# Two-layer network: convolution, state-space scan, gated linear attention and switch-routed experts

A Trainium2 kernel in raw Bass, and a series of changes to it. Each change is traced through the code, then its result is given.

The kernel walks 16 units of two batches each through two pipelined loops built by `units`, in which the engines' bodies between them work on units `u`, `u - 1` and `u - 2` in one step. The first loop does convolution, layer normalisation and the state scan. The second does the first expert layer, gated linear attention built up in levels over `near_ps` and `far_ps`, and the switch routing, whose rows Pool scatters to `slots` by indirect DMA. A last loop over 16 experts loads the rows, multiplies them and scatters the results into `out`. Engines run independently and are ordered only by counting semaphores in `s`, with most waits computed from the unit or expert number.

## The inputs

The reference program's inputs, by name, type and shape:

~~~text
x: float32 [32, 250, 64]
L0_tok_W0: float32 [128, 256]
L0_tok_b0: float32 [128]
L0_tok_W1: float32 [128, 512]
L0_tok_b1: float32 [128]
L0_tok_W2: float32 [128, 1024]
L0_tok_b2: float32 [128]
L0_tok_pos: float32 [1, 250, 128]
L0_attn_A_real: float32 [64]
L0_attn_A_imag: float32 [64]
L0_attn_B_mat: float32 [64, 128]
L0_attn_C_mat: float32 [128, 64]
L0_attn_D_vec: float32 [128]
L0_ffn_Wg: float32 [128, 16]
L0_ffn_bg: float32 [16]
L0_ffn_We: float32 [16, 128, 128]
L0_ffn_be: float32 [16, 128]
L1_attn_Wq: float32 [128, 128]
L1_attn_bq: float32 [128]
L1_attn_Wk: float32 [128, 128]
L1_attn_bk: float32 [128]
L1_attn_Wv: float32 [128, 128]
L1_attn_bv: float32 [128]
L1_attn_Wa: float32 [128, 128]
L1_attn_ba: float32 [128]
L1_ffn_switch_w: float32 [16, 128]
L1_ffn_switch_b: float32 [16]
L1_ffn_expert_w: float32 [16, 128, 128]
L1_ffn_expert_b: float32 [16, 128]
~~~

## The kernel

This version passes the check below. Parts that the changes do not touch are left out, as marked.

~~~python
from contextlib import ExitStack
import concourse.bass as bass
from concourse import mybir
ALU = mybir.AluOpType
ACT = mybir.ActivationFunctionType
AX_X = mybir.AxisListType.X
F32 = mybir.dt.float32
BF16 = mybir.dt.bfloat16
I32 = mybir.dt.int32
P = 128
B = 32
S_IN = 250
D_IN = 64
PATCH = 16
L = S_IN - PATCH + 1
BU = 2
W = BU * L
U = B // BU
NTOK = B * L
TAPS = PATCH // 2
XT = S_IN - 1
N_STATE = 64
E = 16
LN_EPS = 1e-5
ATTN_EPS = 1e-6
TILE = 128
TPB = 2
LP = TPB * TILE
NT = BU * TPB
RT = 94
RM = W // RT
CAP = int(1.2 * NTOK / E)
ET = 113
EM = -(-CAP // ET)
REGION = ET * EM
ROW = 2 * P + 2
NOWHERE = 1.0e6
DT = 0.01
DAMP_MIN = 0.0005
LN_EXP = "natural_log_exp_and_others"
WB_IN = 16 * 9
PADS = 2 * 4 + 2
R_STEPS = 15
LEVELS = [1, 2, 4, 8, 16]
CONSTS = [("ident", P), ("center", P), ("mean", P), ("ones", P), ("upper", P), ("diag32", 32)] + \
    [(f"level{s}", 32) for s in LEVELS] + [("first_wins", E), ("slot_base", E), ("expert_id", E), ("token", RM)]
C_OFF = {}
C_W = 0
# ... lines 49 to 51 left out
def kernel_body(nc, ins, slots, out):
    ctx = ExitStack()
    with ctx:
        def sb(name, shape, dt=F32):
            return ctx.enter_context(nc.sbuf_tensor(name, shape, dt))
        def pb(name, n=1):
            return ctx.enter_context(nc.psum_tensor(name, [P, n, 512], F32))
        def sem(name):
            return ctx.enter_context(nc.semaphore(name))
        cst = sb("cst", [P, C_W])
        def const(name):
            a, b = C_OFF[name]
            return cst[:, a:b]
# ... lines 65 to 105 left out
        u3 = sb("u3", [P, BU, LP])
        q = [sb(f"q{i}", [P, BU, LP]) for i in range(2)]
        k = [sb(f"k{i}", [P, BU, LP]) for i in range(2)]
        a = [sb(f"a{i}", [P, BU, LP]) for i in range(2)]
        v = [sb(f"v{i}", [P, NT, P + 1]) for i in range(2)]
        qs = sb("qs", [P, BU * LP])
        prod = {n: sb(f"prod{n}", [P, BU * LP // n]) for n in (2, 4, 8, 16, 32, 64)}
        near = sb("near", [P, NT, 32])
        attn = sb("attn", [P, BU, 3, P])
        den = sb("den", [P, BU, TPB])
        rden = sb("rden", [P, BU, TPB])
        mixed = sb("mixed", [P, NT, P])
        h3 = [sb(f"h3_{i}", [P, W]) for i in range(2)]
        u4 = sb("u4", [P, W])
        wswitch = sb("wswitch", [P, E])
        bswitch = sb("bswitch", [RT, E])
        upper_bf = sb("upper_bf", [RT, RT], BF16)
        ones_bf = sb("ones_bf", [RT, RT], BF16)
        r1 = {n: sb(f"r_{n}", [RT, RM, E]) for n in "logit shifted exps first cand rank ranked based".split()}
        onehot = sb("onehot", [RT, RM, E], BF16)
        r0 = {n: sb(f"r0_{n}", [RT, RM]) for n in "top best total prob rank base over slotf tok".split()}
        slot = [sb(f"slot{i}", [RT, RM], I32) for i in range(2)]
        seen = sb("seen", [RT, E])
        pay = [sb(f"pay{i}", [RT, RM, ROW]) for i in range(2)]
        plain = [sb(f"plain{i}", [RT, RM, P]) for i in range(2)]
        turn = sb("turn", [1, 2])
        empty = sb("empty", [ET, EM, ROW])
        wexp = sb("wexp", [P, E, P])
        bexp = sb("bexp", [ET, E, P])
        rows = [sb(f"rows{i}", [ET, EM, ROW]) for i in range(2)]
        ut = sb("ut", [P, EM, ET])
        res = [sb(f"res{i}", [ET, EM, P]) for i in range(2)]
        where = [sb(f"where{i}", [ET, EM], I32) for i in range(2)]
        pair = [pb(f"pair{i}", 2) for i in range(4)]
        psH, psC, psV, psB, psY, psC2, psV2, psM = [p[:, i, :] for p in pair for i in range(2)]
        bk = [p[:, i, :] for p in pair for i in range(2)]
        near_ps, far_ps, route_ps = pair[1], pair[2], pair[3]
        names = """cst_in weights_in ssm_in_dma conv_w x0 x1 conv_done h0 cen1 sq1 var1 std1 rstd1 u1_ready bu vin_ready
            scan_done state_ready y1 dterm h1 cen2 sq2_ready var2 std2_ready rstd2_ready u2_ready msum_ready
            dve_setup tables eps_ready
            wb_in empty_ready turn_ready prefilled route_bf pads_ready gate_pe gate_dve gate_act pick_ready
            wsel0 wsel1 ffn_y ffn_done h2 cen3 sq3 var3 ln3 rstd3 u3_ready q_mm k_mm a_mm v_mm q_ready k_ready a_ready v_ready
            qs_ready lv1 lv2 lv4 lv8 lv16 lv32 lv64 lv128 upd masked near_placed far_placed cross_placed
            av den_ready rden_ready mixed_ready mixed_T h3
            cen4 sq4 var4 ln4 rstd4 u4_ready r_dve ranks_read r_shifted exps_ready onehot_ready prob_ready
            u4T hT pay_u pay_h slot_ready plain_ready plain_out0 plain_out1 sent0 sent1
            rows0 rows1 rowsT ut_ready expert_y res_mm res_ready where_ready done0 done1""".split()
        s = {n: sem(n) for n in names}
        def units(eng, body, depth):
            peel = depth + depth % 2
            for u in range(peel):
                body(u, u % 2)
            with eng.Fori(peel // 2, U // 2) as k:
                body(2 * k, 0)
                body(2 * k + 1, 1)
            for u in range(U, U + depth):
                body(u, u % 2)
        def live(u, k=0):
            return not isinstance(u, int) or 0 <= u - k < U
        def need(eng, name, value):
            if not isinstance(value, int) or value > 0:
                eng.wait_ge(s[name], value)
        def dma_slot(eng, name, u, par):
            each = 16 * (RM if name == "sent" else 1)
            eng.wait_ge(s[f"{name}{par}"], u // 2 * each if isinstance(u, int) else (u - par) * (each // 2))
        def seg(t, u):
            return t[:, bass.ds(u * W, W)]
        def two(ap):
            return ap.rearrange("p (b t) -> p b t", b=BU)
        def near_at(n):
            bank, c = (0, n * P) if n < 2 else ((n + 1) % 2, 0)
            return near_ps[:, bank, c:c + P]
        block = ctx.enter_context(nc.Block())
        @block.sync
        def _(sp):
# ... lines 181 to 185 left out
            def load_x(k, par):
                u = 2 * k + par
                need(sp, "conv_done", u - 1)
                sp.dma_start(xin[par][:, :, :], ins["x2"][:, bass.ds(u * BU, BU), :]).then_inc(s[f"x{par}"], 16)
# ... lines 190 to 192 left out
            for dst, name in ((wg, "wg"), (gate_b, "bg"), (be0, "be"), (bv, "bv"), (wswitch, "wswitch"),
                              (bswitch, "bswitch")):
                sp.dma_start(dst[:, :], ins[name]).then_inc(s["wb_in"], 16)
            sp.dma_start(wqkav[:, :, :], ins["wqkav"]).then_inc(s["wb_in"], 16)
            sp.dma_start(wexp[:, :, :], ins["wexp"]).then_inc(s["wb_in"], 16)
            sp.dma_start(bexp[:, :, :], ins["bexp"]).then_inc(s["wb_in"], 16)
            sp.dma_start(ssm_in[:, :], ins["ssm_in"]).then_inc(s["ssm_in_dma"], 16)
            sp.dma_start(ssm_out[:, :], ins["ssm_out"]).then_inc(s["ssm_in_dma"], 16)
# ... lines 201 to 203 left out
            def load_expert(k, par):
                u = 2 * k + par
                need(sp, "ffn_y", u - 1)
                for b in range(BU):
                    e = sp.value_load(pick[0:1, bass.ds(u * BU + b, 1)], min_val=0, max_val=E - 1)
                    sp.dma_start(wsel[par][:, b, :], ins["we"][bass.ds(e, 1), :, :].rearrange("e d o -> (e d) o"))\
                      .then_inc(s[f"wsel{par}"], 16)
            def store_plain(k, par):
                u = 2 * k + par
                need(sp, "plain_ready", u + 1)
                sp.dma_start(out[bass.ds(u * W, W), :].rearrange("(m p) f -> p m f", p=RT), plain[par][:, :, :])\
                  .then_inc(s[f"plain_out{par}"], 16)
            sp.wait_ge(s["pick_ready"], 1)
            load_expert(0, 0)
            load_expert(0, 1)
# ... lines 219 to 228 left out
            def load_rows(t, par):
                e = 2 * t + par
                need(sp, "res_ready", e - 1)
                need(sp, "where_ready", e - 1)
                sp.dma_start(rows[par][:, :, :], slots[bass.ds(e * REGION, REGION), :].rearrange("(p m) c -> p m c", m=EM))\
                  .then_inc(s[f"rows{par}"], 16)
            load_rows(0, 0)
            load_rows(0, 1)
            with sp.Fori(1, E // 2) as t:
                load_rows(t, 0)
                load_rows(t, 1)
        @block.gpsimd
        def _(pool):
            pool.memset(empty[:, :, :], 0.0).then_inc(s["empty_ready"], 1)
            pool.wait_ge(s["empty_ready"], 1)
            pool.memset(empty[:, :, ROW - 1:ROW], NOWHERE).then_inc(s["empty_ready"], 1)
            for t in q + k:
                pool.memset(t[:, :, L:LP], 0.0).then_inc(s["pads_ready"], 1)
            for t in a:
                pool.memset(t[:, :, L:LP], 1.0).then_inc(s["pads_ready"], 1)
            for t in v:
                pool.memset(t[:, :, P:P + 1], 1.0).then_inc(s["pads_ready"], 1)
            pool.memset(u3[:, :, L:LP], 0.0).then_inc(s["pads_ready"], 1)
            pool.memset(attn[:, :, :, :], 0.0).then_inc(s["pads_ready"], 1)
            pool.wait_ge(s["pads_ready"], PADS)
            pool.memset(turn[:, :], 0.0).then_inc(s["turn_ready"], 1)
            pool.wait_ge(s["turn_ready"], 1)
            def gate_dmas(n):
                need(pool, "turn_ready", n + 1)
                pool.tensor_tensor(turn[:, 0:1], turn[:, 1:2], turn[:, 1:2], ALU.add).then_inc(s["turn_ready"], 1)
            def body(u, par):
                y = u - 2
                if live(y):
                    need(pool, "slot_ready", y + 1)
                    need(pool, "plain_ready", y + 1)
                    gate_dmas(y)
                    for m in range(RM):
                        pool.indirect_dma_start(
                            out=slots, out_offset=bass.IndirectOffsetOnAxis(ap=slot[par][:, m:m + 1], axis=0),
                            in_=pay[par][:, m, :], in_offset=None, bounds_check=E * REGION - 1, oob_is_err=False)\
                            .then_inc(s[f"sent{par}"], 16)
            pool.wait_ge(s["prefilled"], 16 * E)
            units(pool, body, 2)
            def scatter(t, par):
                e = 2 * t + par
                need(pool, "res_ready", e + 1)
                need(pool, "where_ready", e + 1)
                gate_dmas(U + e)
                for m in range(EM):
                    pool.indirect_dma_start(
                        out=out, out_offset=bass.IndirectOffsetOnAxis(ap=where[par][:, m:m + 1], axis=0),
                        in_=res[par][:, m, :], in_offset=None, bounds_check=NTOK - 1, oob_is_err=False)\
                        .then_inc(s[f"done{par}"], 16)
            for par in range(2):
                pool.wait_ge(s[f"plain_out{par}"], 16 * U // 2)
            with pool.Fori(0, E // 2) as t:
                scatter(t, 0)
                scatter(t, 1)
            for par in range(2):
                pool.wait_ge(s[f"done{par}"], 16 * EM * E // 2)
        @block.tensor
        def _(pe):
            pe.wait_ge(s["conv_w"], 1)
            def x_wait(u, par):
                if isinstance(u, int):
                    pe.wait_ge(s[f"x{par}"], 16 * (u // 2 + 1))
                else:
                    pe.wait_ge(s[f"x{par}"], (u - par) * 8 + 16)
            def conv(u, par, a, b):
                for j in range(a, b):
                    mm = pe.matmul(psH[:, 0:W], wconv[:, j, :], xin[par][:, :, 2 * j:2 * j + L],
                                   start=(j == 0), stop=(j == TAPS - 1))
                if b == TAPS:
                    mm.then_inc(s["conv_done"], 1)
            def body(u, par):
                v, y = u - 1, u - 2
                if live(y):
                    need(pe, "state_ready", y + 1)
                    need(pe, "h1", y)
                    pe.matmul(psY[:, 0:W], ssm_out[:, :], state[:, :], start=True, stop=True).then_inc(s["y1"], 1)
                if live(u):
                    x_wait(u, par)
                    need(pe, "h0", u)
                    conv(u, par, 0, 2)
                if live(v):
                    need(pe, "h0", v + 1)
                    need(pe, "u1_ready", v)
                    pe.matmul(psC[:, 0:W], const("center"), seg(h, v), start=True, stop=True).then_inc(s["cen1"], 1)
                if live(y):
                    need(pe, "h1", y + 1)
                    need(pe, "u2_ready", y)
                    pe.matmul(psC2[:, 0:W], const("center"), seg(h, y), start=True, stop=True).then_inc(s["cen2"], 1)
                if live(u):
                    conv(u, par, 2, 4)
                if live(v):
                    need(pe, "sq1", v + 1)
                    need(pe, "std1", v)
                    pe.matmul(psV[:, 0:W], const("mean"), sq[:, :], start=True, stop=True).then_inc(s["var1"], 1)
                if live(y):
                    need(pe, "sq2_ready", y + 1)
                    need(pe, "std2_ready", y)
                    pe.matmul(psV2[:, 0:W], const("mean"), sq2[:, :], start=True, stop=True).then_inc(s["var2"], 1)
                if live(u):
                    conv(u, par, 4, 6)
                if live(v):
                    need(pe, "u1_ready", v + 1)
                    need(pe, "vin_ready", v)
                    pe.matmul(psB[:, 0:W], ssm_in[:, :], u1[:, :], start=True, stop=True).then_inc(s["bu"], 1)
                if live(u):
                    conv(u, par, 6, 8)
# ... lines 339 to 341 left out
            gps = bk[0]
            pe.wait_ge(s["wb_in"], WB_IN)
            pe.wait_ge(s["msum_ready"], U)
            pe.wait_ge(s["h0"], U)
            pe.wait_ge(s["vin_ready"], U)
            pe.wait_ge(s["h1"], U)
            pe.matmul(gps[0:B, 0:E], msum[:, :], wg[:, :], start=True, stop=True).then_inc(s["gate_pe"], 1)
            pe.wait_ge(s["gate_dve"], 2)
            pe.matmul(bk[1][0:E, 0:B], gs[:, 3 * E:4 * E], const("ident")[0:B, 0:B], start=True, stop=True)
            pe.matmul(bk[2][0:1, 0:B], pick_f[:, :], const("ident")[0:B, 0:B], start=True, stop=True)\
              .then_inc(s["gate_pe"], 1)
            pe.wait_ge(s["gate_dve"], 3)
            pe.matmul(bk[3][:, 0:B], const("ones")[0:E, :], gT[:, :], start=True, stop=True)
            pe.matmul(bk[4][:, 0:B], be0[:, :], gT[:, :], start=True, stop=True).then_inc(s["gate_pe"], 1)
            pe.wait_ge(s["gate_dve"], 4)
            pe.wait_ge(s["pads_ready"], PADS)
            pe.wait_ge(s["route_bf"], 2)
            def near_level(n, kk, qq):
                for m in range(NT):
                    for g in range(4):
                        at = m * TILE + 32 * g
                        mm = pe.matmul(near_at(n)[32 * g:32 * g + 32, m * 32:m * 32 + 32],
                                       kk[:, at:at + 32], qq[:, at:at + 32], start=True, stop=True)
                return mm
            def far_level(kk, size):
                for m in range(NT):
                    for at in range(0, TILE, 2 * size):
                        c = m * TILE + at
                        mm = pe.matmul(far_ps[at:at + size, 0, c + size:c + 2 * size], kk[:, c:c + size],
                                       qs[:, c + size:c + 2 * size], start=True, stop=True)
                return mm
            def body(u, par):
                v_, y = u - 1, u - 2
                vp = 1 - par
                kf = k[vp][:, :, :].rearrange("p b t -> p (b t)")
                qf = q[vp][:, :, :].rearrange("p b t -> p (b t)")
                if live(v_):
                    need(pe, "qs_ready", v_ + 1)
                    need(pe, "k_ready", v_ + 1)
                    need(pe, "q_ready", v_ + 1)
                    need(pe, "mixed_ready", v_)
                    near_level(0, kf, qf)
                    near_level(1, kf, qs).then_inc(s["lv1"], 1)
                if live(u):
                    if isinstance(u, int):
                        pe.wait_ge(s[f"wsel{par}"], 32 * (u // 2 + 1))
                    else:
                        pe.wait_ge(s[f"wsel{par}"], (u - par) * 16 + 32)
                    need(pe, "a_ready", u)
                    for b in range(BU):
                        mm = pe.matmul(bk[0][:, b * L:(b + 1) * L], wsel[par][:, b, :],
                                       u2[:, bass.ds(u * W + b * L, L)], start=True, stop=True)
                    mm.then_inc(s["ffn_y"], 1)
                for n, size in enumerate((2, 4, 8, 16)):
                    if live(v_):
                        need(pe, "upd", v_ * 7 + n + 1)
                        if n > 0:
                            need(pe, "masked", v_ * 6 + n + 1)
                        near_level(n + 2, kf, qs).then_inc(s[f"lv{size}"], 1)
                    if size == 2 and live(y):
                        need(pe, "h3", y + 1)
                        need(pe, "plain_ready", y)
                        pe.matmul(bk[6][:, 0:W], const("center"), h3[par][:, :], start=True, stop=True).then_inc(s["cen4"], 1)
                    if size == 4 and live(u):
                        need(pe, "h2", u + 1)
                        need(pe, "v_ready", u)
                        pe.matmul(bk[1][:, 0:W], const("center"), seg(h, u), start=True, stop=True).then_inc(s["cen3"], 1)
                    if size == 8 and live(y):
                        need(pe, "sq4", y + 1)
                        pe.matmul(bk[7][:, 0:W], const("mean"), sq2[:, :], start=True, stop=True).then_inc(s["var4"], 1)
                    if size == 16 and live(u):
                        need(pe, "sq3", u + 1)
                        need(pe, "ffn_done", u + 1)
                        pe.matmul(bk[0][:, 0:W], const("mean"), sq[:, :], start=True, stop=True).then_inc(s["var3"], 1)
                if live(v_):
                    need(pe, "upd", v_ * 7 + 5)
                    need(pe, "h3", v_)
                    far_level(kf, 32).then_inc(s["lv32"], 1)
                if live(y):
                    need(pe, "u4_ready", y + 1)
# ... lines 422 to 429 left out
                if live(v_):
                    need(pe, "upd", v_ * 7 + 6)
                    far_level(kf, 64).then_inc(s["lv64"], 1)
                if live(u):
                    need(pe, "u3_ready", u + 1)
# ... lines 435 to 437 left out
                if live(v_):
                    need(pe, "upd", v_ * 7 + 7)
                    for b in range(BU):
                        mm = pe.matmul(far_ps[:, 1, b * P:(b + 1) * P], kf[:, b * LP:b * LP + TILE],
                                       qs[:, b * LP + TILE:(b + 1) * LP], start=True, stop=True)
                    mm.then_inc(s["lv128"], 1)
                if live(u):
                    need(pe, "q_ready", u + 1)
# ... lines 446 to 464 left out
                if live(v_):
                    need(pe, "near_placed", v_ * 4 + 4)
                    need(pe, "far_placed", v_ * 3 + 3)
                    need(pe, "cross_placed", v_ + 1)
                    need(pe, "v_ready", v_ + 1)
                    for b in range(BU):
                        pe.matmul(near_ps[:, b, 0:P + 1], attn[:, b, 0, :], v[vp][:, b * TPB, :], start=True, stop=True)
                        pe.matmul(near_ps[:, b, P + 1:2 * P + 2], attn[:, b, 1, :], v[vp][:, b * TPB, :],
                                  start=True, stop=False)
                        mm = pe.matmul(near_ps[:, b, P + 1:2 * P + 2], attn[:, b, 2, :], v[vp][:, b * TPB + 1, :],
                                       start=False, stop=True)
                    mm.then_inc(s["av"], 1)
                    need(pe, "mixed_ready", v_ + 1)
                    for m in range(NT):
# ... lines 479 to 509 left out
        def _(act):
            def body(u, par):
                v, y = u - 1, u - 2
                if live(v):
                    need(act, "cen1", v + 1)
                    need(act, "var1", v)
                    act.activation(sq[:, :], psC[:, 0:W], ACT.Square).then_inc(s["sq1"], 1)
                if live(y):
                    need(act, "cen2", y + 1)
                    need(act, "var2", y)
                    act.activation(sq2[:, :], psC2[:, 0:W], ACT.Square).then_inc(s["sq2_ready"], 1)
                if live(v):
                    need(act, "var1", v + 1)
                    need(act, "rstd1", v)
                    act.activation(std[:, :], psV[:, 0:W], ACT.Ln, bias=eps[:, :]).then_inc(s["std1"], 1)
                    need(act, "std1", v + 1)
                    need(act, "u1_ready", v)
                    act.activation(rstd[:, :], std[:, :], ACT.Exp, scale=-0.5).then_inc(s["rstd1"], 1)
                if live(y):
                    need(act, "var2", y + 1)
                    need(act, "rstd2_ready", y)
                    act.activation(std2[:, :], psV2[:, 0:W], ACT.Ln, bias=eps[:, :]).then_inc(s["std2_ready"], 1)
                    need(act, "std2_ready", y + 1)
                    need(act, "u2_ready", y)
                    act.activation(rstd2[:, :], std2[:, :], ACT.Exp, scale=-0.5).then_inc(s["rstd2_ready"], 1)
            act.wait_ge(s["empty_ready"], 2)
            for e in range(E):
                act.dma_start(slots[e * REGION:(e + 1) * REGION, :].rearrange("(p m) c -> p m c", m=EM), empty[:, :, :])\
                   .then_inc(s["prefilled"], 16)
            act.wait_ge(s["eps_ready"], 1)
            act.wait_ge(s["tables"], 1)
            act.activation(tab[:, 12:13], tab[:, 11:12], ACT.Sqrt).then_inc(s["tables"], 1)
            act.preload_act_table_set(LN_EXP)
            units(act, body, 2)
            act.wait_ge(s["gate_dve"], 1)
            act.activation(gs[:, 2 * E:3 * E], gs[:, E:2 * E], ACT.Exp).then_inc(s["gate_act"], 1)
            act.wait_ge(s["gate_dve"], 4)
            act.wait_ge(s["pads_ready"], PADS)
            def body(u, par):
                v_, y = u - 1, u - 2
# ... lines 550 to 559 left out
                    need(act, "var4", y)
                    act.activation(sq2[:, :], bk[6][:, 0:W], ACT.Square).then_inc(s["sq4"], 1)
                if live(u):
                    need(act, "cen3", u + 1)
                    need(act, "var3", u)
                    act.activation(sq[:, :], bk[1][:, 0:W], ACT.Square).then_inc(s["sq3"], 1)
                act.preload_act_table_set(LN_EXP)
                if live(y):
                    need(act, "var4", y + 1)
                    act.activation(std2[:, :], bk[7][:, 0:W], ACT.Ln, bias=eps[:, :]).then_inc(s["ln4"], 1)
                    need(act, "ln4", y + 1)
                    need(act, "u4_ready", y)
                    act.activation(rstd2[:, :], std2[:, :], ACT.Exp, scale=-0.5).then_inc(s["rstd4"], 1)
                if live(u):
                    need(act, "var3", u + 1)
                    act.activation(std[:, :], bk[0][:, 0:W], ACT.Ln, bias=eps[:, :]).then_inc(s["ln3"], 1)
                    need(act, "ln3", u + 1)
                    need(act, "u3_ready", u)
                    act.activation(rstd[:, :], std[:, :], ACT.Exp, scale=-0.5).then_inc(s["rstd3"], 1)
                if live(y):
                    need(act, "r_shifted", y + 1)
                    act.activation(r1["exps"][:, :, :], r1["shifted"][:, :, :], ACT.Exp).then_inc(s["exps_ready"], 1)
                if live(v_):
                    need(act, "av", v_)
                    need(act, "lv64", v_ + 1)
                    need(act, "masked", v_ * 6 + 6)
                    for g in range(4):
                        act.copy(attn[32 * g:32 * g + 32, :, 0:3:2, 32 * g:32 * g + 32],
                                 near[32 * g:32 * g + 32, :, :].rearrange("p (b t) c -> p b t c", b=BU))\
                           .then_inc(s["near_placed"], 1)
                    for lo, n in ((0, 32), (64, 32), (0, 64)):
                        act.copy(attn[lo:lo + n, :, 0:3:2, lo + n:lo + 2 * n],
                                 far_ps[lo:lo + n, 0, :].rearrange("p (b t c) -> p b t c", b=BU, t=TPB)
                                 [:, :, :, lo + n:lo + 2 * n]).then_inc(s["far_placed"], 1)
                if live(u):
                    need(act, "q_mm", u + 1)
                    act.activation(q[par][:, :, 0:L], two(bk[0][:, 0:W]), ACT.Relu, bias=cols[:, 6:7]).then_inc(s["q_ready"], 1)
                    need(act, "k_mm", u + 1)
                    act.activation(k[par][:, :, 0:L], two(bk[1][:, 0:W]), ACT.Relu, bias=cols[:, 7:8]).then_inc(s["k_ready"], 1)
                if live(v_):
                    need(act, "lv128", v_ + 1)
                    act.copy(attn[:, :, 1, :], far_ps[:, 1, 0:BU * P].rearrange("p (b c) -> p b c", b=BU))\
                       .then_inc(s["cross_placed"], 1)
                if live(y):
                    need(act, "u4T", y + 1)
                    need(act, "prob_ready", y + 1)
                    if live(y, 2):
                        dma_slot(act, "sent", y, par)
                    for m in range(RM):
                        src = bk[6][0:RT, m * P:(m + 1) * P] if m < 4 else bk[7][0:RT, 384:512]
                        act.activation(pay[par][:, m, 0:P], src, ACT.Copy, scale=r0["prob"][:, m:m + 1])\
                           .then_inc(s["pay_u"], 1)
                if live(u):
                    need(act, "a_mm", u + 1)
                    act.activation(a[par][:, :, 0:L], two(bk[0][:, 0:W]), ACT.Sigmoid, bias=cols[:, 8:9]).then_inc(s["a_ready"], 1)
                if live(y):
                    need(act, "hT", y + 1)
                    act.copy(pay[par][:, 0:4, P:2 * P], bk[6][0:RT, :].rearrange("p (m f) -> p m f", m=4))\
                       .then_inc(s["pay_h"], 1)
                    need(act, "ranks_read", y + 1)
                    act.copy(pay[par][:, 4, P:2 * P], bk[7][0:RT, 384:512]).then_inc(s["pay_h"], 1)
            units(act, body, 2)
            def turn_rows(t, par):
                e = 2 * t + par
                need(act, "rowsT", e + 1)
                need(act, "expert_y", e)
                act.copy(ut[:, 0:4, :], pair[0][:, 0, 0:4 * ET].rearrange("p (m r) -> p m r", m=4))
                act.copy(ut[:, 4, :], pair[0][:, 1, 0:ET]).then_inc(s["ut_ready"], 1)
            turn_rows(0, 0)
            turn_rows(0, 1)
# ... lines 630 to 633 left out
        def _(dve):
            steps = [0]
            def then(ins):
                steps[0] += 1
                ins.then_inc(s["dve_setup"], 1)
                dve.wait_ge(s["dve_setup"], steps[0])
# ... lines 640 to 705 left out
            dve.wait_ge(s["cst_in"], 16)
            dve.tensor_copy(upper_bf[:, :], const("upper")[0:RT, 0:RT]).then_inc(s["route_bf"], 1)
            dve.memset(ones_bf[:, :], 1.0).then_inc(s["route_bf"], 1)
            def over_batches(ap):
                return ap.rearrange("p (a t) -> p a t", a=1).to_broadcast([P, BU, L])
            def body(u, par):
                v, y = u - 1, u - 2
                if live(y):
                    need(dve, "y1", y + 1)
                    need(dve, "dterm", y + 1)
                    dve.tensor_tensor(seg(h, y), seg(h, y), psY[:, 0:W], ALU.add).then_inc(s["h1"], 1)
                if live(v):
                    need(dve, "rstd1", v + 1)
                    need(dve, "bu", v)
                    need(dve, "dterm", v)
                    dve.tensor_tensor(u1[:, :], psC[:, 0:W], rstd[:, :], ALU.mult).then_inc(s["u1_ready"], 1)
                if live(v):
                    need(dve, "bu", v + 1)
                    need(dve, "scan_done", v)
                    dve.tensor_tensor(two(vin[:, :]), two(psB[:, 0:W]), over_batches(tin[:, :]),
                                      ALU.mult).then_inc(s["vin_ready"], 1)
                if live(y):
                    need(dve, "rstd2_ready", y + 1)
                    dve.tensor_tensor(seg(u2, y), psC2[:, 0:W], rstd2[:, :], ALU.mult).then_inc(s["u2_ready"], 1)
                if live(v):
                    need(dve, "vin_ready", v + 1)
                    need(dve, "state_ready", v)
                    need(dve, "y1", v)
                    dve.tensor_tensor_scan(state[:, :], decay[:, :, :].rearrange("p b t -> p (b t)"), vin[:, :], 0.0,
                                           ALU.mult, ALU.add).then_inc(s["scan_done"], 1)
                    need(dve, "u1_ready", v + 1)
                    dve.scalar_tensor_tensor(seg(h, v), u1[:, :], cols[:, 5:6], seg(h, v), ALU.mult,
                                             ALU.add).then_inc(s["dterm"], 1)
                if live(y):
                    need(dve, "u2_ready", y + 1)
                    dve.tensor_reduce(msum[:, bass.ds(y * BU, BU)], two(seg(u2, y)), AX_X, ALU.add)\
                       .then_inc(s["msum_ready"], 1)
                if live(v):
                    need(dve, "scan_done", v + 1)
                    dve.tensor_tensor(two(state[:, :]), two(state[:, :]), over_batches(tout[:, :]),
                                      ALU.mult).then_inc(s["state_ready"], 1)
                if live(u):
                    need(dve, "conv_done", u + 1)
                    dve.scalar_tensor_tensor(two(seg(h, u)), two(psH[:, 0:W]), 1.0 / 3.0, over_batches(posb[:, :]),
                                             ALU.mult, ALU.add).then_inc(s["h0"], 1)
            units(dve, body, 2)
            def chain(ins, name):
                ins.then_inc(s[name], 1)
            g = lambda i: gs[:, i * E:(i + 1) * E]
            g1 = lambda i: gs[:, 7 * E + i:7 * E + i + 1]
            dve.wait_ge(s["wb_in"], WB_IN)
            dve.wait_ge(s["gate_pe"], 1)
            then(stt(g(0), bk[0][0:B, 0:E], 1.0 / L, gate_b[:, :], ALU.mult, ALU.add))
            then(dve.tensor_reduce(g1(0), g(0), AX_X, ALU.max))
            ts(g(1), g(0), g1(0), None, ALU.subtract).then_inc(s["gate_dve"], 1)
            then(ts(g(4), g(0), g1(0), None, ALU.is_equal))
            then(tt(g(4), g(4), const("first_wins")[0:B, :], ALU.mult))
            then(dve.tensor_reduce(g1(1), g(4), AX_X, ALU.max))
            then(ts(g(4), g(4), g1(1), None, ALU.is_equal))
            dve.wait_ge(s["gate_act"], 1)
            then(dve.tensor_reduce(g1(2), g(2), AX_X, ALU.add))
            then(dve.reciprocal(g1(3), g1(2)))
            then(ts(g(3), g(4), g1(3), None, ALU.mult))
            then(tt(g(5), g(4), const("expert_id")[0:B, :], ALU.mult))
            dve.tensor_reduce(pick_f[:, :], g(5), AX_X, ALU.add).then_inc(s["gate_dve"], 1)
            dve.wait_ge(s["gate_pe"], 2)
            dve.tensor_copy(pick[:, :], bk[2][0:1, 0:B]).then_inc(s["pick_ready"], 1)
            dve.tensor_copy(gT[:, :], bk[1][0:E, 0:B]).then_inc(s["gate_dve"], 1)
            dve.wait_ge(s["gate_pe"], 3)
            then(dve.tensor_copy(gate[:, :], bk[3][:, 0:B]))
            dve.tensor_copy(gbias[:, :], bk[4][:, 0:B]).then_inc(s["gate_dve"], 1)
            then(dve.memset(seen[:, :], 0.0))
            then(dve.tensor_copy(r0["tok"][:, :], const("token")[0:RT, :]))
            dve.wait_ge(s["gate_dve"], 4)
            dve.wait_ge(s["pads_ready"], PADS)
            def halves(ap, size):
                x = ap.rearrange("p (n two c) -> p n two c", two=2, c=size)
                return x[:, :, 0, :], x[:, :, 1, :]
            def route(ap):
                return ap.rearrange("p (m o) -> p m o", o=1).to_broadcast([RT, RM, E])
            def per_expert(ap):
                return ap.rearrange("p (o e) -> p o e", o=1).to_broadcast([RT, RM, E])
            def body(u, par):
                v_, y = u - 1, u - 2
                vp = 1 - par
                kf = k[vp][:, :, :].rearrange("p b t -> p (b t)")
                qf = q[vp][:, :, :].rearrange("p b t -> p (b t)")
                af = a[vp][:, :, :].rearrange("p b t -> p (b t)")
                def grow(size, n):
                    block = af if size == 1 else prod[size][:, :]
                    tl, tr = halves(block, 1)
                    ql, qr = halves(qs[:, :], size)
                    kl, kr = halves(kf, size)
                    shape = [P, BU * LP // (2 * size), size]
                    if size <= 16:
                        need(dve, "masked", v_ * 6 + {1: 1, 2: 2, 4: 3, 8: 4, 16: 5}[size])
                    if size == 1:
                        need(dve, "lv1", v_ + 1)
                    else:
                        need(dve, f"lv{size}", v_ + 1)
                        need(dve, "upd", v_ * 7 + n)
                    if size < 64:
                        tt(prod[2 * size][:, :], tl[:, :, 0], tr[:, :, 0], ALU.mult)
                    tt(qr, qr, tl.to_broadcast(shape), ALU.mult)
                    tt(kl, kl, tr.to_broadcast(shape), ALU.mult).then_inc(s["upd"], 1)
                def mask(n, size):
                    src = near_at(n).rearrange("p (m c) -> p m c", m=NT)
                    if n == 0:
                        need(dve, "lv1", v_ + 1)
                        need(dve, "near_placed", v_ * 4)
                        m = const("diag32").rearrange("p (o c) -> p o c", o=1).to_broadcast([P, NT, 32])
                        tt(near[:, :, :], src, m, ALU.mult).then_inc(s["masked"], 1)
                    else:
                        m = const(f"level{size}").bitcast(I32).rearrange("p (o c) -> p o c", o=1).to_broadcast([P, NT, 32])
                        dve.copy_predicated(near[:, :, :], m, src).then_inc(s["masked"], 1)
                if live(v_):
                    need(dve, "q_ready", v_ + 1)
                    need(dve, "a_ready", v_ + 1)
                    need(dve, "lv128", v_)
                    tt(qs[:, :], qf, af, ALU.mult).then_inc(s["qs_ready"], 1)
                    need(dve, "k_ready", v_ + 1)
                    need(dve, "qs_ready", v_ + 1)
                    mask(0, 0)
                    grow(1, 0)
                    mask(1, 1)
                if live(u):
                    need(dve, "ffn_done", u + 1)
                    tt(seg(h, u), seg(h, u), ffn[:, :], ALU.add).then_inc(s["h2"], 1)
                if live(v_):
                    grow(2, 1)
                    mask(2, 2)
                    grow(4, 2)
                    mask(3, 4)
                    grow(8, 3)
                    mask(4, 8)
                if live(y):
                    need(dve, "rstd4", y + 1)
                    need(dve, "u4T", y)
                    tt(u4[:, :], bk[6][:, 0:W], rstd2[:, :], ALU.mult).then_inc(s["u4_ready"], 1)
                if live(v_):
                    grow(16, 4)
                    mask(5, 16)
                if live(u):
                    need(dve, "rstd3", u + 1)
                    need(dve, "v_mm", u)
                    tt(u3[:, :, 0:L], two(bk[1][:, 0:W]), two(rstd[:, :]), ALU.mult).then_inc(s["u3_ready"], 1)
                if live(v_):
                    grow(32, 5)
                if live(y):
                    r = r1
                    need(dve, "u4T", y + 1)
                    n = [0]
                    def step(ins):
                        n[0] += 1
                        ins.then_inc(s["r_dve"], 1)
                        dve.wait_ge(s["r_dve"], y * R_STEPS + n[0])
# ... lines 862 to 873 left out
                if live(v_):
                    grow(64, 6)
                if live(y):
                    need(dve, "exps_ready", y + 1)
# ... lines 878 to 883 left out
                if live(u):
                    need(dve, "v_mm", u + 1)
                    need(dve, "av", u - 1)
                    tt(v[par][:, :, 0:P], bk[1][:, :].rearrange("p (m f) -> p m f", m=NT),
                       bv[:, :].rearrange("p (o f) -> p o f", o=1).to_broadcast([P, NT, P]), ALU.add)\
# ... lines 889 to 906 left out
                if live(v_):
                    need(dve, "av", v_ + 1)
                    pd = near_ps[:, :, 0:TPB * (P + 1)].rearrange("p b (t f) -> p b t f", t=TPB)
                    ts(den[:, :, :], pd[:, :, :, P], ATTN_EPS, None, ALU.add).then_inc(s["den_ready"], 1)
# ... lines 911 to 949 left out
def kernel(**inputs):
# ... lines 951 to 955 left out
    def conv_w(w):
        return np.ascontiguousarray(w.T.reshape(-1, P, P).transpose(1, 0, 2))
# ... lines 958 to 965 left out
    arrays = {
# ... lines 967 to 969 left out
        "wg": i["L0_ffn_Wg"], "bg": np.tile(i["L0_ffn_bg"], (B, 1)), "be": i["L0_ffn_be"], "we": i["L0_ffn_We"],
        "bv": np.tile(i["L1_attn_bv"], (P, 1)),
        "wqkav": np.ascontiguousarray(np.stack([i[f"L1_attn_W{n}"].T for n in "qkav"], axis=1)),
        "wswitch": np.ascontiguousarray(i["L1_ffn_switch_w"].T), "bswitch": np.tile(i["L1_ffn_switch_b"], (RT, 1)),
        "wexp": np.ascontiguousarray(i["L1_ffn_expert_w"].transpose(2, 0, 1)),
        "bexp": np.tile(i["L1_ffn_expert_b"][None], (ET, 1, 1)),
# ... lines 976 to 980 left out
    for name, a in arrays.items():
        sent[f"in_{name}"] = a
        args[name] = nc.dram_tensor(f"in_{name}", a.shape, _mybir.dt.from_np(a.dtype), kind="ExternalInput").ap()
    slots = nc.dram_tensor("slots", (E * REGION, ROW), F32, kind="Internal").ap()
    out = nc.dram_tensor("out_0", (NTOK, P), F32, kind="ExternalOutput").ap()
# ... lines 986 to 988 left out
def constants():
# ... lines 990 to 994 left out
    parts = {
        "ident": eye, "center": eye - 1.0 / P, "mean": np.full((P, P), 1.0 / P), "ones": np.ones((P, P)),
        "upper": (p[:, None] <= p[None, :]), "diag32": j == t,
        "first_wins": np.tile(E - np.arange(E), (P, 1)), "slot_base": np.tile(np.arange(E) * REGION, (P, 1)), "expert_id": np.tile(np.arange(E), (P, 1)),
# ... lines 999 to 1004 left out
~~~

## The check

Each version is built for the chip and then run in the instruction-level simulator with its race detector on. The run must end, and the outputs must be finite and agree with the reference within bounds. A version can fail by a data race (a PSUM bank conflict among them), a semaphore race, a deadlock, NaN or inf, wrong values, a read of memory that it has not written, or a refusal by the build. The simulator fills memory that was never written with NaN and refuses most reads of bytes that still belong to an earlier tile.

## Change 1, to the kernel above

~~~diff
--- before.py
+++ after.py
@@ -143,7 +143,7 @@
         names = """cst_in weights_in ssm_in_dma conv_w x0 x1 conv_done h0 cen1 sq1 var1 std1 rstd1 u1_ready bu vin_ready
             scan_done state_ready y1 dterm h1 cen2 sq2_ready var2 std2_ready rstd2_ready u2_ready msum_ready
             dve_setup tables eps_ready
-            wb_in empty_ready turn_ready prefilled route_bf pads_ready gate_pe gate_dve gate_act pick_ready
+            wb_in empty_ready prefilled route_bf pads_ready gate_pe gate_dve gate_act pick_ready
             wsel0 wsel1 ffn_y ffn_done h2 cen3 sq3 var3 ln3 rstd3 u3_ready q_mm k_mm a_mm v_mm q_ready k_ready a_ready v_ready
             qs_ready lv1 lv2 lv4 lv8 lv16 lv32 lv64 lv128 upd masked near_placed far_placed cross_placed
             av den_ready rden_ready mixed_ready mixed_T h3
@@ -251,17 +251,12 @@
             pool.memset(u3[:, :, L:LP], 0.0).then_inc(s["pads_ready"], 1)
             pool.memset(attn[:, :, :, :], 0.0).then_inc(s["pads_ready"], 1)
             pool.wait_ge(s["pads_ready"], PADS)
-            pool.memset(turn[:, :], 0.0).then_inc(s["turn_ready"], 1)
-            pool.wait_ge(s["turn_ready"], 1)
-            def gate_dmas(n):
-                need(pool, "turn_ready", n + 1)
-                pool.tensor_tensor(turn[:, 0:1], turn[:, 1:2], turn[:, 1:2], ALU.add).then_inc(s["turn_ready"], 1)
             def body(u, par):
                 y = u - 2
                 if live(y):
+                    pool.wait_ge(s["prefilled"], 16 * E)
                     need(pool, "slot_ready", y + 1)
                     need(pool, "plain_ready", y + 1)
-                    gate_dmas(y)
                     for m in range(RM):
                         pool.indirect_dma_start(
                             out=slots, out_offset=bass.IndirectOffsetOnAxis(ap=slot[par][:, m:m + 1], axis=0),
@@ -271,9 +266,9 @@
             units(pool, body, 2)
             def scatter(t, par):
                 e = 2 * t + par
+                pool.wait_ge(s["plain_out0"], 16 * U // 2)
                 need(pool, "res_ready", e + 1)
                 need(pool, "where_ready", e + 1)
-                gate_dmas(U + e)
                 for m in range(EM):
                     pool.indirect_dma_start(
                         out=out, out_offset=bass.IndirectOffsetOnAxis(ap=where[par][:, m:m + 1], axis=0),
~~~

The change deletes `turn_ready` and `gate_dmas`, so no Pool `tensor_tensor` precedes the indirect DMAs, and adds waits on `prefilled` in `body` and `plain_out0` in `scatter`. Two things are to be checked: whether each indirect DMA reads `slot`, `pay`, `where` and `res` only after their writers have finished, and whether the added waits on `prefilled` and `plain_out0` name totals that those semaphores reach.

In Pool's `body`, `need(pool, "slot_ready", y + 1)` and `need(pool, "plain_ready", y + 1)` still stand ahead of the RM = 5 indirect DMAs that read `slot[par]` and `pay[par]`. In `scatter`, `need(pool, "res_ready", e + 1)` and `need(pool, "where_ready", e + 1)` still stand ahead of the five that read `where[par]` and `res[par]`. The deleted `tensor_tensor` touched only `turn` and waited only on `turn_ready`, which only Pool raised, so it told Pool nothing about those four buffers. A DMA engine waits on no semaphore; the issuing sequencer waits before dispatch. The four waits therefore hold the DMAs directly.

The scalar engine starts E = 16 prefill DMAs that add 16 each to `prefilled`: 256, which is `16 * E`. Pool has passed this same wait before `units(pool, body, 2)`. For `plain_out0`, `16 * U // 2` is 128, and eight even units storing 16 each make 128. Pool has passed that too, in the `for par in range(2)` loop ahead of `pool.Fori(0, E // 2)`. Both added waits find totals already reached.

Verdict: it passes the check.

Result: the version passed the check.

## Change 2, on top of change 1

~~~diff
--- before.py
+++ after.py
@@ -128,7 +128,6 @@
         seen = sb("seen", [RT, E])
         pay = [sb(f"pay{i}", [RT, RM, ROW]) for i in range(2)]
         plain = [sb(f"plain{i}", [RT, RM, P]) for i in range(2)]
-        turn = sb("turn", [1, 2])
         empty = sb("empty", [ET, EM, ROW])
         wexp = sb("wexp", [P, E, P])
         bexp = sb("bexp", [ET, E, P])
@@ -145,7 +144,7 @@
             dve_setup tables eps_ready
             wb_in empty_ready prefilled route_bf pads_ready gate_pe gate_dve gate_act pick_ready
             wsel0 wsel1 ffn_y ffn_done h2 cen3 sq3 var3 ln3 rstd3 u3_ready q_mm k_mm a_mm v_mm q_ready k_ready a_ready v_ready
-            qs_ready lv1 lv2 lv4 lv8 lv16 lv32 lv64 lv128 upd masked near_placed far_placed cross_placed
+            qs_ready lv0 lv1 lv2 lv4 lv8 lv16 lv32 lv64 lv128 upd masked near_placed far_placed cross_placed
             av den_ready rden_ready mixed_ready mixed_T h3
             cen4 sq4 var4 ln4 rstd4 u4_ready r_dve ranks_read r_shifted exps_ready onehot_ready prob_ready
             u4T hT pay_u pay_h slot_ready plain_ready plain_out0 plain_out1 sent0 sent1
@@ -254,9 +253,9 @@
             def body(u, par):
                 y = u - 2
                 if live(y):
-                    pool.wait_ge(s["prefilled"], 16 * E)
                     need(pool, "slot_ready", y + 1)
                     need(pool, "plain_ready", y + 1)
+                    pool.wait_ge(s["prefilled"], 16 * E)
                     for m in range(RM):
                         pool.indirect_dma_start(
                             out=slots, out_offset=bass.IndirectOffsetOnAxis(ap=slot[par][:, m:m + 1], axis=0),
@@ -266,9 +265,9 @@
             units(pool, body, 2)
             def scatter(t, par):
                 e = 2 * t + par
-                pool.wait_ge(s["plain_out0"], 16 * U // 2)
                 need(pool, "res_ready", e + 1)
                 need(pool, "where_ready", e + 1)
+                pool.wait_ge(s["prefilled"], 16 * E)
                 for m in range(EM):
                     pool.indirect_dma_start(
                         out=out, out_offset=bass.IndirectOffsetOnAxis(ap=where[par][:, m:m + 1], axis=0),
@@ -375,7 +374,7 @@
                     need(pe, "k_ready", v_ + 1)
                     need(pe, "q_ready", v_ + 1)
                     need(pe, "mixed_ready", v_)
-                    near_level(0, kf, qf)
+                    near_level(0, kf, qf).then_inc(s["lv0"], 1)
                     near_level(1, kf, qs).then_inc(s["lv1"], 1)
                 if live(u):
                     if isinstance(u, int):
@@ -806,7 +805,7 @@
                 def mask(n, size):
                     src = near_at(n).rearrange("p (m c) -> p m c", m=NT)
                     if n == 0:
-                        need(dve, "lv1", v_ + 1)
+                        need(dve, "lv0", v_ + 1)
                         need(dve, "near_placed", v_ * 4)
                         m = const("diag32").rearrange("p (o c) -> p o c", o=1).to_broadcast([P, NT, 32])
                         tt(near[:, :, :], src, m, ALU.mult).then_inc(s["masked"], 1)
~~~

The change drops `turn`, moves or replaces Pool's `prefilled` and `plain_out0` waits, and makes `mask(0, 0)` wait on a new semaphore `lv0`, raised after `near_level(0, kf, qf)`. Two things are to be checked: whether `scatter` writes `out` only after both plain stores have landed, and whether `mask(0, 0)` reads its bank of `near_ps` while the tensor engine is not writing that bank.

Ahead of `pool.Fori(0, E // 2)` stands `pool.wait_ge(s[f"plain_out{par}"], 16 * U // 2)` for both values of `par`. Each parity has eight stores of 16, which is 128, the value awaited. Every `scatter` follows those waits, so the plain stores have landed without the in-loop wait. The `prefilled` value of 256 was also awaited earlier, before `units(pool, body, 2)`. This place holds.

`near_at(0)` and `near_at(1)` both lie in bank 0 of `near_ps`, at columns 0 to 127 and 128 to 255. The tensor engine issues 16 matmuls for `near_level(0, kf, qf)`, raises `lv0` on the last, and goes on with 16 more for `near_level(1, kf, qs)` with no wait between.

In unit 0 the vector engine passes `need(dve, "lv0", v_ + 1)` at 1, and `mask(0, 0)` reads all 128 partitions of bank 0 while the second group may still be writing it. Disjoint columns do not help: the Trainium skill's "PSUM — Partial Sum Buffer" says that two engines on one bank and quadrant collide whatever the bytes. No later wait precedes the read, so it races with those matmuls.

Verdict: it fails with a data race.

Result: the version failed with a data race.

~~~text
PsumBankConflict: PSUM bank conflict (core 0): DVE READ(pair1) and the earlier PE WRITE(pair1) both use PSUM bank 2, partitions 0-31, and nothing orders them: the earlier instruction is PE instruction #269 and engine DVE is only synchronized with PE instructions through #256. Two engines may not access one 2048-byte PSUM bank within the same 32-partition quadrant at the same time, reads included and whether or not their bytes overlap (here partitions 0-31 on PE and 0-127 on DVE): the bank is one single-ported RAM per partition and the hardware does not arbitrate. On trn2 the NEFF runs to completion and NRT reports TRAINIUM_NC_ERROR_TYPE_PSUM_COLLISION (NRT_EXEC_COMPLETED_WITH_ERR, code 1004), a colliding read can return corrupted data and a colliding Activation or DVE write is mostly dropped; measured for every pairing of a PE write, an Activation read or write and a DVE read or write in one block, clean across quadrants and across banks. Order the two with a semaphore wait, or put them on different banks. (neuron-cc's scheduler fences such pairs, in a pass concourse does not run; Tile serializes the accesses to each PSUM bank.)
[cut]
~~~

## Change 3, to the kernel above

~~~diff
--- before.py
+++ after.py
@@ -253,15 +253,14 @@
             pool.wait_ge(s["pads_ready"], PADS)
             pool.memset(turn[:, :], 0.0).then_inc(s["turn_ready"], 1)
             pool.wait_ge(s["turn_ready"], 1)
-            def gate_dmas(n):
-                need(pool, "turn_ready", n + 1)
-                pool.tensor_tensor(turn[:, 0:1], turn[:, 1:2], turn[:, 1:2], ALU.add).then_inc(s["turn_ready"], 1)
+            def gate_dmas():
+                pool.tensor_tensor(turn[:, 0:1], turn[:, 1:2], turn[:, 1:2], ALU.add)
             def body(u, par):
                 y = u - 2
                 if live(y):
                     need(pool, "slot_ready", y + 1)
                     need(pool, "plain_ready", y + 1)
-                    gate_dmas(y)
+                    gate_dmas()
                     for m in range(RM):
                         pool.indirect_dma_start(
                             out=slots, out_offset=bass.IndirectOffsetOnAxis(ap=slot[par][:, m:m + 1], axis=0),
@@ -273,7 +272,7 @@
                 e = 2 * t + par
                 need(pool, "res_ready", e + 1)
                 need(pool, "where_ready", e + 1)
-                gate_dmas(U + e)
+                gate_dmas()
                 for m in range(EM):
                     pool.indirect_dma_start(
                         out=out, out_offset=bass.IndirectOffsetOnAxis(ap=where[par][:, m:m + 1], axis=0),
~~~

The change keeps the Pool `tensor_tensor` on `turn` in `gate_dmas` but removes its wait on `turn_ready` and its increment. Two things are to be checked: whether successive writes of `turn[:, 0:1]` are ordered with respect to each other, and whether the indirect DMAs after `gate_dmas` read `slot`, `pay`, `where` and `res` only once their writers have finished.

`gate_dmas()` now issues `pool.tensor_tensor(turn[:, 0:1], turn[:, 1:2], turn[:, 1:2], ALU.add)` with no `then_inc`. Pool's loop runs its first live bodies at `k` = 1: `body(2, 0)` has `y` = 0 and `body(3, 1)` has `y` = 1. Both write `turn[:, 0:1]`. Between the two writes Pool waits for `slot_ready` and `plain_ready` to reach 2, and issues five DMAs that raise `sent0`.

None of these counts is raised by the first `tensor_tensor` or by a later Pool compute instruction. Issuing a later Pool instruction does not show that an earlier one has completed. The second write of `turn` is therefore unordered against the first, a write-after-write race. Every such write stores 0.0 + 0.0 and no printed line reads column 0, so a chip's outputs would not be harmed; the race detector's rule is what is broken.

The DMAs' own inputs are in order: `slot_ready` and `plain_ready` in `body`, and `res_ready` and `where_ready` in `scatter`, are awaited ahead of them in Pool's stream.

Verdict: it fails with a data race.

Result: the version failed with a data race.

~~~text
RaceCondition: Single-core race (core 0)
WRITE(turn) without proper synchronization with prior op WRITE(turn) which is Pool instruction #19, but this WRITE is only synchronized with Pool instructions through #17.
Prior Instruction I-347 :  PL TensorTensor wait:S[plain_ready]>=R[Pool_tmp_343] out=[dt.float32@turn_set:[[2, 1], [1, 1]]] in=[dt.float32@turn_set+1:[[2, 1], [1, 1]], dt.float32@turn_set+1:[[2, 1], [1, 1]]] op=AluOpType.add 
Current Instruction I-365 :  PL TensorTensor wait:S[plain_ready]>=R[Pool_tmp_341] out=[dt.float32@turn_set:[[2, 1], [1, 1]]] in=[dt.float32@turn_set+1:[[2, 1], [1, 1]], dt.float32@turn_set+1:[[2, 1], [1, 1]]] op=AluOpType.add 
~~~

## Change 4, on top of change 1

~~~diff
--- before.py
+++ after.py
@@ -128,7 +128,6 @@
         seen = sb("seen", [RT, E])
         pay = [sb(f"pay{i}", [RT, RM, ROW]) for i in range(2)]
         plain = [sb(f"plain{i}", [RT, RM, P]) for i in range(2)]
-        turn = sb("turn", [1, 2])
         empty = sb("empty", [ET, EM, ROW])
         wexp = sb("wexp", [P, E, P])
         bexp = sb("bexp", [ET, E, P])
@@ -252,9 +251,15 @@
             pool.memset(attn[:, :, :, :], 0.0).then_inc(s["pads_ready"], 1)
             pool.wait_ge(s["pads_ready"], PADS)
             def body(u, par):
-                y = u - 2
-                if live(y):
-                    pool.wait_ge(s["prefilled"], 16 * E)
+                v_, y = u - 1, u - 2
+                if live(v_):
+                    need(pool, "masked", v_ * 6 + 6)
+                    need(pool, "av", v_)
+                    for g in range(4):
+                        cp = pool.tensor_copy(attn[32 * g:32 * g + 32, :, 0:3:2, 32 * g:32 * g + 32],
+                                              near[32 * g:32 * g + 32, :, :].rearrange("p (b t) c -> p b t c", b=BU))
+                        cp.then_inc(s["near_placed"], 1)
+                if live(y):
                     need(pool, "slot_ready", y + 1)
                     need(pool, "plain_ready", y + 1)
                     for m in range(RM):
@@ -266,7 +271,6 @@
             units(pool, body, 2)
             def scatter(t, par):
                 e = 2 * t + par
-                pool.wait_ge(s["plain_out0"], 16 * U // 2)
                 need(pool, "res_ready", e + 1)
                 need(pool, "where_ready", e + 1)
                 for m in range(EM):
~~~

The change adds Pool copies from `near` into `attn` that increment `near_placed`, keeps the scalar engine's copies, and removes `turn` and the waits on `prefilled` and `plain_out0` inside Pool's loops. Two things are to be checked: whether the remaining waits order the scatters after the prefill and plain stores, and whether every wait on `near_placed` implies that all copies of that unit are complete.

Pool still passes `pool.wait_ge(s["prefilled"], 16 * E)` before `units(pool, body, 2)`, and 16 prefill DMAs of 16 make that 256. Ahead of `pool.Fori(0, E // 2)` it still waits for both `plain_out` semaphores at 128, eight stores of 16 each. These waits precede every indirect DMA into `slots` and `out`, so the first place holds.

Pool raises `near_placed` four times a unit and the kept `act.copy` loop another four: eight. The tensor engine waits for `v_ * 4 + 4` and the vector engine for `v_ * 4`. A count of 4 can be two copies from each engine, which leaves parts of `attn` unwritten by either.

The copies themselves clash before that count is used. In unit 0 Pool waits for `masked` at 6; the scalar engine waits for `lv64` at 1 and the same `masked` value. With `g` = 0 both write `attn[0:32, :, 0:3:2, 0:32]`. No printed wait of the scalar engine is on `near_placed`, and Pool waits on nothing that the scalar copies raise. Two engines write the same bytes of `attn` with no order between them, a data race.

Verdict: it fails with a data race.

Result: the version failed with a data race.

~~~text
RaceCondition: Single-core race (core 0)
WRITE(attn) without proper synchronization with prior op WRITE(attn) which is Pool instruction #17, but this WRITE is only synchronized with Pool instructions through #16.
Prior Instruction I-335 :  PL TensorCopy wait:S[masked]>=6 out=[dt.float32@attn_set:[[768, 32], [384, 2], [256, 2], [1, 32]]] in=[dt.float32@near_set:[[128, 32], [1, 128]]]  update:S[near_placed]++1
Current Instruction I-1768 : ACT TensorCopy wait:S[masked]>=6 out=[dt.float32@attn_set:[[768, 32], [384, 2], [256, 2], [1, 32]]] in=[dt.float32@near_set:[[128, 32], [1, 128]]]  update:S[near_placed]++1
~~~

## Change 5, to the kernel above

~~~diff
--- before.py
+++ after.py
@@ -797,8 +797,6 @@
                     ql, qr = halves(qs[:, :], size)
                     kl, kr = halves(kf, size)
                     shape = [P, BU * LP // (2 * size), size]
-                    if size <= 16:
-                        need(dve, "masked", v_ * 6 + {1: 1, 2: 2, 4: 3, 8: 4, 16: 5}[size])
                     if size == 1:
                         need(dve, "lv1", v_ + 1)
                     else:
~~~

The change removes from `grow` the wait on `masked` that was made for sizes up to 16. Two things are to be checked: whether each `copy_predicated` into `near` starts only after the preceding `mask` has finished writing `near`, and whether each `mask` still reads its `near_ps` region only after the matching `near_level` has completed.

`mask(0, 0)` writes all of `near` with `tt` and raises `masked`. `grow(1, 0)` follows with three `tt` instructions on `prod[2]`, `qs` and `k`, and then `mask(1, 1)` writes `near` again with `copy_predicated`. The `else` branch of `mask` holds no wait. The deleted line in `grow` asked for `masked` at `v_ * 6 + 1` and was the only wait between the two writes that named the first one's completion. What is left, `need(dve, "lv1", v_ + 1)`, counts tensor-engine work and was already met before `mask(0, 0)`.

In unit 0 the `copy_predicated` is therefore unordered against the `tt` that fills `near`, a write-after-write race. The Trainium skill's "VectorE: DVE Perf Modes" says a same-engine hazard it measured vanished with one intervening operation, and three lie here, so what is broken is the semaphore order that the race detector demands.

The reads of `near_ps` stay in order: `mask(0, 0)` awaits `lv1` itself, and the masks for sizes 1, 2, 4, 8 and 16 each follow a `grow` that awaits the `lv` semaphore of that size.

Verdict: it fails with a data race.

Result: the version failed with a data race.

~~~text
RaceCondition: Single-core race (core 0)
WRITE(near) without proper synchronization with prior op WRITE(near) which is DVE instruction #279, but this WRITE is only synchronized with DVE instructions through #278.
Prior Instruction I-2433 : DVE TensorTensor wait:S[lv1]>=1 out=[dt.float32@near_set:[[128, 128], [1, 128]]] in=[dt.float32@pair1_set:[[1024, 128], [1, 128]], dt.float32@cst_set+640:[[885, 128], [0, 4], [1, 32]]] op=AluOpType.mult  update:S[masked]++1
Current Instruction I-2438 : DVE CopyPredicated out=[dt.float32@near_set:[[128, 128], [1, 128]]] in=[dt.int32@cst_set+672:[[885, 128], [0, 4], [1, 32]], dt.float32@pair1_set+128:[[1024, 128], [1, 128]]]  update:S[masked]++1
~~~

## Change 6, to the kernel above

~~~diff
--- before.py
+++ after.py
@@ -273,7 +273,6 @@
                 e = 2 * t + par
                 need(pool, "res_ready", e + 1)
                 need(pool, "where_ready", e + 1)
-                gate_dmas(U + e)
                 for m in range(EM):
                     pool.indirect_dma_start(
                         out=out, out_offset=bass.IndirectOffsetOnAxis(ap=where[par][:, m:m + 1], axis=0),
~~~

The change removes the call `gate_dmas(U + e)` from `scatter` and leaves `gate_dmas(y)` in the Pool `body`. Two things are to be checked: whether the indirect DMAs in `scatter` read `res` and `where` only after `res_ready` and `where_ready` have reached their values, and whether every remaining wait on `turn_ready` is met by the remaining increments.

In `scatter`, `need(pool, "res_ready", e + 1)` and `need(pool, "where_ready", e + 1)` now stand directly before the EM = 5 indirect DMAs that read `where[par]` and `res[par]`. With `e = 2 * t + par` and eight trips, the awaited values run from 1 to 16. A semaphore wait for a DMA is made by the issuing sequencer before dispatch, so each group of five is sent only after both counts are reached. The removed `tensor_tensor` touched only `turn` and waited only on `turn_ready`, so it carried no order for `res` or `where`.

`turn_ready` is 1 after the `memset` of `turn`. `units(pool, body, 2)` peels `u` = 0 and 1, where `y` is negative, runs `k` = 1 to 7 for `y` = 0 to 13, and ends with `y` = 14 and 15: 16 calls of `gate_dmas(y)`. Call `y` waits for `y + 1`, and the memset plus the `y` earlier calls have raised exactly that. The last call brings the count to 17. The calls that awaited 17 to 32 are the ones removed, so no wait is left short and successive writes of `turn` stay ordered.

Verdict: it passes the check.

Result: the version passed the check.
